# A change to a kernel

A Trainium2 kernel in raw Bass. Each change is traced through the code before it is run; then its result is given, and at the end why.

## The kernel

This version passes the check below. Parts that the changes do not touch are left out, as marked.

~~~python
import concourse.bass as bass
from concourse import mybir
from contextlib import ExitStack
F32 = mybir.dt.float32
FP16 = mybir.dt.float16
I32 = mybir.dt.int32
U32 = mybir.dt.uint32
ALU = mybir.AluOpType
ACT = mybir.ActivationFunctionType
AX = mybir.AxisListType
ds = bass.ds
def graph_layer_kernel(nc, x, src, dst, W0, b0, W1, b1, W2, b2, Wf, bf, Wqkv, Wout, gamma,
                       U_i, V_i, b_i, U_f, V_f, b_f, U_c, V_c, b_c, U_o, V_o, b_o, out):
    P = nc.NUM_PARTITIONS
    N, D = x.shape
    E = src.shape[0]
    KH = D // P
    NT = -(-N // P)
    NP = NT * P
    LAST = N - (NT - 1) * P
    HEADS, DH = 8, 32
    SCALE = DH ** -0.5
    EPS = 1e-5
    LAYERS = 3
    G, GR = 4, 32
    UG, SU = 6, 3
    BG = UG * SU
    NG = BG * (-(-N // (BG * G)))
    NU = NG // UG
    ND = NG * G
    US = NT * G
    ET = -(-E // P)
    EL = E - (ET - 1) * P
    ER = (E - P) // GR + 2
    EB = -(-ER // P)
    NGP = -(-NG // 64) * 64
    HG = NGP // 2
    CW = 512
    CHUNKS = [(c, min(CW, ND - c)) for c in range(0, ND, CW)]
    CH, L, UN = 32, 80, 8
    USED = -(-N // L)
    WARM = 3
    SKIP = UN
    COARSE = 7 * UN
    TOL = 2.0 ** -15
    TC = 4
    GW = KH * CH
    assert CH * L == NP and (NT - 2) % 3 == 0
    y_dram = nc.dram_tensor("y_dram", (NP, 2 * D), FP16, kind="Internal").ap()
    ctx = ExitStack()
    with ctx:
        def sb(name, shape, dt):
            return ctx.enter_context(nc.sbuf_tensor(name, shape, dt))
        def sem(name):
            return ctx.enter_context(nc.semaphore(name))
        ps = [ctx.enter_context(nc.psum_tensor(f"bank{i}", [P, 512], F32)) for i in range(8)]
        X = sb("X", [P, NT, D], F32)
        hT = sb("hT", [P, KH, NP], F32)
        AT = sb("AT", [P, NT, ND], FP16)
        Yp = sb("Yp", [P, NT, 2, D], FP16)
        rz = sb("rz", [P, ND + ND // 2], F32)
        inv = rz[:, 0:ND]
# ... lines 63 to 65 left out
        tmp = sb("tmp", [P, KH, CW], F32)
        ident = sb("ident", [P, P], F32)
        ones_h = sb("ones_h", [P, P], FP16)
        ones_f = sb("ones_f", [P, P], F32)
# ... lines 70 to 75 left out
        flag = sb("flag", [1, 4], I32)
# ... lines 77 to 79 left out
        gen_iota = sb("gen_iota", [P, CW], I32)
        gen_src = sb("gen_src", [P, 1], U32)
        gen_dst = sb("gen_dst", [P, 1], I32)
        gen_col = sb("gen_col", [P, 1], F32)
        norms = sb("norms", [P, 3], F32)
        bound = sb("bound", [P, 3], F32)
        scale = sb("scale", [P, LAYERS, 2], I32)
        scale_f = scale[:, :, :].bitcast(F32)
        expo = sb("expo", [P, 1], I32)
        degree = sb("degree", [1, 4, 8], F32)
        at32 = AT[:, :, :].rearrange("p a b -> p (a b)").bitcast(F32)
        yp32 = Yp[:, :, :, :].rearrange("p a b c -> p (a b c)").bitcast(F32)
        cut = [0]
        def early(n):
            cut[0] += n
            return at32[:, cut[0] - n:cut[0]]
        wqkv = early(KH * 3 * D).rearrange("p (k n) -> p k n", k=KH)
        wout = early(KH * D).rearrange("p (k n) -> p k n", k=KH)
        gam = early(D)
# ... lines 99 to 117 left out
        def build(n32):
            cut2[0] += n32
            assert cut2[0] <= ND + ND // 2
            return rz[:, cut2[0] - n32:cut2[0]]
        onehot_u = build(2 * BG * US // 2).bitcast(FP16).rearrange("p (b g n) -> p b g n", b=2, g=BG)
        onehot_a = build(2 * BG * P // 2).bitcast(FP16).rearrange("p (b g n) -> p b g n", b=2, g=BG)
# ... lines 124 to 130 left out
        inside = sb("inside", [P, NGP], FP16)
# ... lines 132 to 165 left out
        h_hi = st[:, 12 * GW:13 * GW].bitcast(FP16).rearrange("p (b n) -> p b n", b=2)
        h_lo = st[:, 13 * GW:14 * GW].bitcast(FP16).rearrange("p (b n) -> p b n", b=2)
        names = """x_last_loaded wmix_loaded mixvec_loaded edges_loaded bias_loaded
        const_ready iota_ready x_bn x_stat var_done std_done rstd_done xn_ready xt_done xt_copied
        kv_done k_copied kmax_done kmaxb_ready kshift_done kexp_done v_copied v_ones ctx_done
        ctx_den ctx_norm ctx_tr ctx_trc ctxw_done ctxw_copied
        q_done qmax_done qsub_done qexp_done qsum_done qrec_done qn_done qt_done qt_copied
        att_done att_copied att_bn att_stats att_std att_rstd att_n att_added bf_added
        raw_set dve_step first_ready less_done starts_sum start_lo start_ready row_hot edge_fields fields_done
        inside_ready pair_ready hot_ready counts_done counts_stored
        cnt_done inv_a inv_done some_done
        wd_done y_done y_hi y_lo cat_added agg_done u_done t1_done t2_done t3_done h_done
        mean2_done norm_ready norm_sum scale_ready
        std2_done rstd2_done x2_bn x2_stat xn2_ready xt2_done xt2_copied
        u_loaded v_loaded gb_loaded g_done g_stored g_wrap v_hi v_lo st_init
        cg_done ci_done co_done gg_done gi_done go_done hc_done c_done tc_done hhi_done h_f32
        hlo_done end_diff end_total end_max end_tr end_flag shift_c noted
        gen_cols gen_hots gen_used y_stored gen_iota_ready graph_flag
        scan_done ht_done y_added out_stored warm_done""".split()
        S = {n: sem(n) for n in names}
# ... lines 186 to 191 left out
        XT = -(-(NT - 1) // (LAYERS + 1))
        ST, FT = 8, 12
        block = ctx.enter_context(nc.Block())
        def col(t):
            return slice(t * P, (t + 1) * P)
        NC = len(CHUNKS)
        def degree_bank(c):
            return ps[(4 + c) % 8]
        def edge_tiles(eng, body):
            body(0, P, True, False)
            with eng.Fori(1, ET - 1) as t:
                body(t, P, False, False)
            body(ET - 1, EL, False, True)
# ... lines 205 to 228 left out
        TW = TC * L
        def gate_input_order(transpose, gates):
            t = 0
            for s in range(-1, NP // TW):
                while t < min(NT, -(-(s + 2) * TW // P)):
                    transpose(t)
                    t += 1
                if s >= 0:
                    gates(s)
# ... lines 238 to 340 left out
                def body(t, rows, first, last):
                    n = p * ET + t
                    pool.wait_ge(S["gen_used"], n + 1)
                    if rows == P:
                        s_, d_ = src[ds(t * P, P)], dst[ds(t * P, P)]
                    else:
                        s_, d_ = src[(ET - 1) * P:E], dst[(ET - 1) * P:E]
                    pool.dma_start(gen_src[0:rows, :], s_.bitcast(U32).rearrange("(p o) -> p o", o=1)) \
                        .then_inc(S["gen_edges", p // NC], 16)
                    pool.dma_start(gen_dst[0:rows, :], d_.rearrange("(p o) -> p o", o=1)) \
                        .then_inc(S["gen_edges", p // NC], 16)
                    if gather:
                        pool.wait_ge(S["gen_edges", p // NC], (t + (p % NC * ET + 1)) * 32)
                        pool.sem_inc(S["noted"], 1)
                        nc.gpsimd.indirect_dma_start(
                            out=gen_rows[0:rows, :], out_offset=None, in_=y_dram[:, :],
                            in_offset=bass.IndirectOffsetOnAxis(ap=gen_src[0:rows, 0:1], axis=0)) \
                            .then_inc(S["gen_gathered", p // NC], 16)
# ... lines 359 to 374 left out
            def transposed_copies(done, copied, dest):
                for t in range(NT):
                    act.wait_ge(S[done], t + 1)
                    nc.scalar.copy(dest[:, :, col(t)], ps[t % 2][:, 0:D].rearrange("p (k n) -> p k n", k=KH)) \
                        .then_inc(S[copied], 1)
# ... lines 380 to 414 left out
            def first_parts(l):
                act.wait_ge(S["scale_ready"], l + 1)
                for t in range(NT):
                    n = l * NT + t
                    act.wait_ge(S["y_done"], n + 1)
                    nc.scalar.activation(Yp[:, t, 0, :], ps[t % 2][:, 0:D], ACT.Identity,
                                         scale=scale_f[:, l, 0:1]).then_inc(S["y_hi"], 1)
# ... lines 422 to 440 left out
            def copy_transposed(t):
                act.wait_ge(S["xt2_done"], t + 1)
                nc.scalar.copy(hT[:, :, col(t)], ps[4 + t % 2][:, 0:D].rearrange("p (k n) -> p k n", k=KH)) \
                    .then_inc(S["xt2_copied"], 1)
            def store_gates(s):
                for b in range(3 * KH):
                    n = s * 3 * KH + b
                    act.wait_ge(S["g_done"], n + 1)
                    dest = xg[:, 0:L, b * CH + TC * s:b * CH + TC * s + TC].rearrange("p t c -> p c t")
                    nc.scalar.activation(dest, ps[n % 4][:, 0:TW].rearrange("p (c t) -> p c t", c=TC),
                                         ACT.Identity, bias=gcol[:, b // KH, b % KH:b % KH + 1]) \
                        .then_inc(S["g_stored"], 1)
# ... lines 453 to 472 left out
        def _(dve):
# ... lines 474 to 477 left out
            nc.vector.memset(v1[:, :, :, P:P + 1], 1.0).then_inc(S["v_ones"], 1)
            def norm_stats(data, ready, done, stats):
                for t in range(NT):
                    ready(t)
                    if t >= 2:
                        dve.wait_ge(S[stats], t - 1)
                    nc.vector.bn_stats(bn6[:, t % 2, :], data[:, t, :]).then_inc(S[done], 1)
                    dve.wait_ge(S[done], t + 1)
                    nc.vector.bn_aggr(stat[:, t, :], bn6[:, t % 2, :]).then_inc(S[stats], 1)
                dve.wait_ge(S[stats], NT)
            def x_ready(t):
                if t % XT == 0 and t < NT - 1:
                    dve.wait_ge(S["x_loaded", t // XT], 16)
                if t == NT - 1:
                    dve.wait_ge(S["x_last_loaded"], 16)
            norm_stats(X, x_ready, "x_bn", "x_stat")
            nc.vector.tensor_scalar(mean[:, :], stat[:, :, 1], EPS, None, ALU.add).then_inc(S["var_done"], 1)
            dve.wait_ge(S["std_done"], 1)
            nc.vector.reciprocal(rstd[:, :], rstd[:, :]).then_inc(S["rstd_done"], 1)
            dve.wait_ge(S["rstd_done"], 1)
            for t in range(NT):
                if t >= 2:
                    dve.wait_ge(S["xt_done"], t - 1)
                nc.vector.tensor_scalar(xn[:, t % 2], X[:, t, :], stat[:, t, 0:1], rstd[:, t:t + 1],
                                        ALU.subtract, ALU.mult).then_inc(S["xn_ready"], 1)
            done = [0]
            log_p, log_g = P.bit_length() - 1, G.bit_length() - 1
            def step(ins):
                done[0] += 1
                ins.then_inc(S["dve_step"], 1)
                dve.wait_ge(S["dve_step"], done[0])
            def rows_below():
                dve.wait_ge(S["edges_loaded"], 96)
                nc.vector.tensor_copy(first[:, :], draw[:, :, 0]).then_inc(S["first_ready"], 1)
                dve.wait_ge(S["first_ready"], 1)
                dve.wait_ge(S["iota_ready"], 12)
                for b in range(EB):
                    nc.vector.tensor_scalar(less[:, b, :], begin[:, :], first[:, b:b + 1], None, ALU.is_gt) \
                        .then_inc(S["less_done"], 1)
            def source_fields():
                nc.vector.tensor_scalar(f_i, sraw, log_p, log_g, ALU.arith_shift_right, ALU.arith_shift_left) \
                    .then_inc(S["edge_fields"], 1)
                nc.vector.tensor_scalar(f_j, draw, G - 1, None, ALU.bitwise_and).then_inc(S["edge_fields"], 1)
                dve.wait_ge(S["edge_fields"], 2)
                nc.vector.tensor_tensor(f_i, f_i, f_j, ALU.bitwise_or).then_inc(S["edge_fields"], 1)
                dve.wait_ge(S["edge_fields"], 3)
                nc.vector.tensor_copy(edge_u, f_i).then_inc(S["edge_fields"], 1)
            def other_fields():
                nc.vector.tensor_scalar(sraw, sraw, P - 1, None, ALU.bitwise_and).then_inc(S["edge_fields"], 1)
                nc.vector.tensor_scalar(draw, draw, log_g, None, ALU.arith_shift_right).then_inc(S["edge_fields"], 1)
                dve.wait_ge(S["edge_fields"], 6)
                nc.vector.tensor_copy(edge_a, sraw).then_inc(S["edge_fields"], 1)
                nc.vector.tensor_copy(edge_g, draw).then_inc(S["edge_fields"], 1)
            def start_rows():
                dve.wait_ge(S["starts_sum"], 1)
                for h in range(2):
                    nc.vector.tensor_scalar(start[:, h * HG:(h + 1) * HG], ps[h][:, 0:HG], -1.0, 0.0,
                                            ALU.add, ALU.max).then_inc(S["start_ready"], 1)
                dve.wait_ge(S["start_ready"], 2)
                for b in range(EB):
                    nc.vector.tensor_scalar(less[:, b, :], start[:, :], row_no[:, b:b + 1], None, ALU.is_equal) \
                        .then_inc(S["row_hot"], 1)
            def window_pairs():
                dve.wait_ge(S["fields_done"], 3)
                for h in range(2):
                    g_ = slice(h * HG, (h + 1) * HG)
                    nc.vector.tensor_tensor(inside[:, g_], ps[6 + h][:, 0:HG], group[:, g_], ALU.is_equal) \
                        .then_inc(S["inside_ready"], 1)
                for h in range(2):
                    g_ = slice(h * HG, (h + 1) * HG)
                    nc.vector.tensor_copy(pair_u[:, g_, :], ps[h][:, 0:HG].unsqueeze(2).to_broadcast([P, HG, 2])) \
                        .then_inc(S["pair_ready"], 1)
                dve.wait_ge(S["inside_ready"], 2)
                for h in range(2):
                    g_ = slice(h * HG, (h + 1) * HG)
                    nc.vector.scalar_tensor_tensor(out=pair_a[:, g_, :],
                                                   in0=ps[4 + h][:, 0:HG].unsqueeze(2).to_broadcast([P, HG, 2]),
                                                   scalar=1.0,
                                                   in1=inside[:, g_].unsqueeze(2).to_broadcast([P, HG, 2]),
                                                   op0=ALU.add, op1=ALU.mult).then_inc(S["pair_ready"], 1)
            def weight_norms(l):
                dve.wait_ge(S["wd_loaded", l], 16)
                dve.wait_ge(S["wcat_loaded", l], 16)
                lower, d_ = Wcat[:, l % 2, :, 0:D], Wd[:, l % 2]
                nc.vector.tensor_tensor(d_, d_, lower, ALU.subtract).then_inc(S["wd_done"], 1)
                dve.wait_ge(S["wd_done"], l + 1)
                square = tmp[:, 0, 0:KH * D] if l == 0 else squares
                sq = square.rearrange("p (k n) -> p k n", k=KH)
                for i, w_ in enumerate((d_, lower)):
                    step(nc.vector.tensor_tensor(sq, w_, w_, ALU.mult))
                    step(nc.vector.tensor_reduce(norms[:, i:i + 1], sq, AX.XY, ALU.add))
                step(nc.vector.tensor_tensor(square[:, 0:KH], bcol[:, l, :], bcol[:, l, :], ALU.mult))
                nc.vector.tensor_reduce(norms[:, 2:3], square[:, 0:KH], AX.X, ALU.add) \
                    .then_inc(S["norm_ready"], 1)
            def set_scale(l):
                dve.wait_ge(S["norm_sum"], l + 1)
                total = ps[1][:, 0:3]
                step(nc.vector.tensor_tensor(bound[:, 1:2], bound[:, 0:1], total[:, 1:2], ALU.mult))
                step(nc.vector.tensor_scalar(expo[:, :], bound[:, 1:2].bitcast(I32), 23, None,
                                             ALU.arith_shift_right))
                step(nc.vector.tensor_scalar(expo[:, :], expo[:, :], -125.0, None, ALU.add))
                step(nc.vector.tensor_scalar(expo[:, :], expo[:, :], 1, None, ALU.arith_shift_right))
                step(nc.vector.tensor_scalar(expo[:, :], expo[:, :], -1.0, 15.0 + 127.0, ALU.mult, ALU.add))
                step(nc.vector.tensor_scalar(expo[:, :], expo[:, :], 127.0, None, ALU.min))
                step(nc.vector.tensor_scalar(scale[:, l, 0:1], expo[:, :], 23, None, ALU.arith_shift_left))
                step(nc.vector.tensor_scalar(expo[:, :], expo[:, :], -1.0, 254.0, ALU.mult, ALU.add))
                step(nc.vector.tensor_scalar(scale[:, l, 1:2], expo[:, :], 23, None, ALU.arith_shift_left))
                step(nc.vector.tensor_copy(norms[:, :], total))
                step(nc.vector.tensor_tensor(bound[:, 1:2], norms[:, 0:1], norms[:, 1:2], ALU.add))
                step(nc.vector.tensor_tensor(bound[:, 1:2], bound[:, 1:2], bound[:, 0:1], ALU.mult))
                step(nc.vector.tensor_scalar(bound[:, 1:2], bound[:, 1:2], 2.0, None, ALU.mult))
                step(nc.vector.tensor_tensor(bound[:, 0:1], bound[:, 1:2], norms[:, 2:3], ALU.add))
                step(nc.vector.tensor_scalar(bound[:, 0:1], bound[:, 0:1], 2.0, None, ALU.mult))
                nc.vector.tensor_scalar(bound[:, 0:1], bound[:, 0:1], 1.0, None, ALU.mult) \
                    .then_inc(S["scale_ready"], 1)
# ... lines 593 to 603 left out
                    other_fields()
                if t == ST + 2:
                    start_rows()
                if t == FT + 4:
                    window_pairs()
            dve.wait_ge(S["bias_loaded"], 48)
            step(nc.vector.memset(bound[:, :], float(D)))
            weight_norms(0)
            set_scale(0)
            dve.wait_ge(S["kmaxb_ready"], 1)
            for t in range(NT):
                rows = LAST if t == NT - 1 else P
                if t >= 2:
                    dve.wait_ge(S["kexp_done"], t - 1)
                nc.vector.tensor_tensor(kshift[0:rows, t % 2], kraw[0:rows, t, :], kmaxb[0:rows],
                                        ALU.subtract).then_inc(S["kshift_done"], 1)
            dve.wait_ge(S["ctx_done"], NT)
            dve.wait_ge(S["iota_ready"], 5)
            for k in range(KH):
                nc.vector.reciprocal(den[:, 2 * k:2 * k + 1], ps[2 + k][:, P:P + 1]).then_inc(S["ctx_den"], 1)
                dve.wait_ge(S["ctx_den"], 2 * k + 1)
                nc.vector.tensor_scalar(den[:, 2 * k + 1:2 * k + 2], den[:, 2 * k:2 * k + 1], SCALE, None,
                                        ALU.mult).then_inc(S["ctx_den"], 1)
                dve.wait_ge(S["ctx_den"], 2 * k + 2)
                nc.vector.scalar_tensor_tensor(out=ctxn[:, k, :], in0=ps[2 + k][:, 0:P],
                                               scalar=den[:, 2 * k + 1:2 * k + 2], in1=hmask,
                                               op0=ALU.mult, op1=ALU.mult).then_inc(S["ctx_norm"], 1)
            def heads(ap):
                return ap.rearrange("p (h c) -> p h c", c=DH)
            def spread(ap):
                return ap.unsqueeze(2).to_broadcast([P, HEADS, DH])
            for t in range(NT + 3):
# ... lines 636 to 650 left out
                if was:
                    dve.wait_ge(S["qsum_done"], t)
                    nc.vector.reciprocal(qmx[:, c, 2, :], qmx[:, c, 1, :]).then_inc(S["qrec_done"], 1)
                if t >= 3:
                    dve.wait_ge(S["att_copied"], t - 2)
# ... lines 656 to 658 left out
                if was:
# ... lines 660 to 662 left out
                    nc.vector.tensor_tensor(heads(qn[:, c]), heads(qs[:, c]), spread(qmx[:, c, 2, :]),
                                            ALU.mult).then_inc(S["qn_done"], 1)
                if t >= 3:
                    dve.wait_ge(S["att_bn"], t - 2)
# ... lines 667 to 669 left out
            dve.wait_ge(S["att_std"], 1)
            nc.vector.reciprocal(rstd[:, :], rstd[:, :]).then_inc(S["att_rstd"], 1)
            dve.wait_ge(S["att_rstd"], 1)
            dve.wait_ge(S["bf_added"], 1)
            def second_part(l, t):
                n = l * NT + t
                if l < LAYERS:
                    dve.wait_ge(S["y_hi"], n + 1)
                    nc.vector.scalar_tensor_tensor(out=Yp[:, t, 1, :], in0=ps[t % 2][:, 0:D],
                                                   scalar=scale_f[:, l, 0:1], in1=Yp[:, t, 0, :],
                                                   op0=ALU.mult, op1=ALU.subtract).then_inc(S["y_lo"], 1)
                else:
                    dve.wait_ge(S["y_done"], n + 1)
# ... lines 683 to 694 left out
            for t in range(NT + 1):
# ... lines 696 to 699 left out
                if t:
                    dve.wait_ge(S["att_n"], t)
                    nc.vector.scalar_tensor_tensor(out=X[:, t - 1, :], in0=att[:, t - 1, :],
                                                   scalar=rstd[:, t - 1:t], in1=X[:, t - 1, :],
                                                   op0=ALU.mult, op1=ALU.add).then_inc(S["att_added"], 1)
                    second_part(0, t - 1)
            def halves(ap, count):
                return ap.rearrange("p (n o) -> p n o", o=2).unsqueeze(1).to_broadcast([P, BG, count, 2])
            dve.wait_ge(S["pair_ready"], 4)
            for n in range(NG // BG):
                if n >= 2:
                    dve.wait_ge(S["counts_done"], (n - 1) * SU)
                g_ = slice(n * BG, (n + 1) * BG)
                for hot, iota, pair, w in ((onehot_u, iota_u, pair_u, US), (onehot_a, iota_a, pair_a, P)):
                    nc.vector.tensor_tensor(hot[:, n % 2].rearrange("p g (n o) -> p g n o", o=2),
                                            halves(iota[:, :], w // 2),
                                            pair[:, g_, :].unsqueeze(2).to_broadcast([P, BG, w // 2, 2]),
                                            ALU.is_equal).then_inc(S["hot_ready"], 1)
            def bounds(c, n):
                c0, w = CHUNKS[c]
                dve.wait_ge(S["cnt_done"], n)
                nc.vector.tensor_scalar(tmp[:, c % 2, 0:w], degree_bank(c)[:, 0:w], 1.0, None, ALU.max) \
                    .then_inc(S["inv_a"], 1)
                nc.vector.tensor_scalar(some[:, c0:c0 + w], degree_bank(c)[:, 0:w], 1.0, None, ALU.min) \
                    .then_inc(S["some_done"], 1)
            def inverse(c, n):
                c0, w = CHUNKS[c]
                dve.wait_ge(S["inv_a"], n)
                nc.vector.reciprocal(inv[:, c0:c0 + w], tmp[:, c % 2, 0:w]).then_inc(S["inv_done"], 1)
            for c, (c0, w) in enumerate(CHUNKS):
                bank = degree_bank(c)[0:1, 0:w]
                dve.wait_ge(S["cnt_done"], c + 1)
                for row, op in enumerate((ALU.add, ALU.max)):
                    nc.vector.tensor_reduce(degree[:, row, c:c + 1], bank, AX.X, op).then_inc(S["dve_step"], 1)
            done[0] += 2 * NC
            dve.wait_ge(S["dve_step"], done[0])
            step(nc.vector.tensor_reduce(degree[:, 2, 0:1], degree[:, 0, 0:NC], AX.X, ALU.add))
            step(nc.vector.tensor_reduce(degree[:, 2, 1:2], degree[:, 1, 0:NC], AX.X, ALU.max))
            step(nc.vector.tensor_scalar(degree[:, 2, 2:3], degree[:, 2, 0:1], float(E), None, ALU.is_equal))
            step(nc.vector.tensor_scalar(degree[:, 2, 3:4], degree[:, 2, 1:2], 2048.0, None, ALU.is_lt))
            nc.vector.tensor_tensor(flag[0:1, 1:2], degree[:, 2, 2:3], degree[:, 2, 3:4], ALU.mult) \
                .then_inc(S["graph_flag"], 1)
            for c in range(NC):
                bounds(c, c + 1)
                inverse(c, c + 1)
            def hot_rows(p):
                c0, w = CHUNKS[p % NC]
                def body(t, rows, first, last):
                    n = p * ET + t
                    dve.wait_ge(S["gen_edges", p // NC], (t + (p % NC * ET + 1)) * 32)
                    nc.vector.tensor_scalar(gen_col[0:rows, :], gen_dst[0:rows, :], -float(c0), None, ALU.add) \
                        .then_inc(S["gen_cols"], 1)
                    dve.wait_ge(S["gen_cols"], n + 1)
                    nc.vector.tensor_scalar(gen_hot[0:rows, 0:w], gen_iota[0:rows, 0:w], gen_col[0:rows, 0:1],
                                            None, ALU.is_equal).then_inc(S["gen_hots"], 1)
                edge_tiles(dve, body)
            for l in range(LAYERS + 1):
# ... lines 757 to 760 left out
                    break
                if l == 0:
                    dve.wait_ge(S["graph_flag"], 1)
                    exact = dve.value_load(flag[0:1, 1:2], min_val=0, max_val=1)
                    with dve.If(exact < 1):
                        dve.wait_ge(S["gen_iota_ready"], 1)
                        for c in range(NC):
                            hot_rows(c)
                            bounds(c, NC + c + 1)
                            inverse(c, NC + c + 1)
                        dve.wait_ge(S["inv_done"], 2 * NC)
                        dve.nop()
                    dve.nop()
                dve.wait_ge(S["inv_done"], len(CHUNKS))
                for c, (c0, w) in enumerate(CHUNKS):
                    m = l * len(CHUNKS) + c
                    with dve.If(exact < 1):
                        hot_rows(NC + m)
                        dve.nop()
                    dve.wait_ge(S["agg_done"], m + 1)
                    if c:
                        dve.wait_ge(S["h_done"], m * KH)
                    else:
                        dve.wait_ge(S["y_lo"], (l + 1) * NT)
                    for k in range(KH):
                        nc.vector.scalar_tensor_tensor(
                            out=tmp[:, k, 0:w], in0=ps[(2 if c % 2 == 0 else 6) + k][:, 0:w],
                            scalar=scale_f[:, l, 1:2], in1=inv[:, c0:c0 + w], op0=ALU.mult, op1=ALU.mult) \
                            .then_inc(S["t1_done"], 1)
                    dve.wait_ge(S["u_done"], m + 1)
                    for k in range(KH):
                        dve.wait_ge(S["t1_done"], m * KH + k + 1)
                        nc.vector.tensor_tensor(tmp[:, k, 0:w], tmp[:, k, 0:w], ps[4 + k][:, 0:w],
                                                ALU.add).then_inc(S["t2_done"], 1)
                    for k in range(KH):
                        dve.wait_ge(S["t2_done"], m * KH + k + 1)
                        nc.vector.scalar_tensor_tensor(out=tmp[:, k, 0:w], in0=tmp[:, k, 0:w],
                                                       scalar=bcol[:, l, k:k + 1], in1=some[:, c0:c0 + w],
                                                       op0=ALU.add, op1=ALU.mult).then_inc(S["t3_done"], 1)
                    if l + 1 < LAYERS and c == 1:
                        weight_norms(l + 1)
                    if l + 1 < LAYERS and c == 2:
                        set_scale(l + 1)
            dve.wait_ge(S["x2_stat"], NT)
            nc.vector.tensor_scalar(mean[:, :], stat[:, :, 1], EPS, None, ALU.add).then_inc(S["mean2_done"], 1)
            dve.wait_ge(S["std2_done"], 1)
            nc.vector.reciprocal(rstd[:, :], rstd[:, :]).then_inc(S["rstd2_done"], 1)
            dve.wait_ge(S["rstd2_done"], 1)
            for t in range(NT):
                if t >= 2:
                    dve.wait_ge(S["xt2_done"], t - 1)
                nc.vector.tensor_scalar(xn2[:, t % 2], X[:, t, :], stat[:, t, 0:1], rstd[:, t:t + 1],
                                        ALU.subtract, ALU.mult).then_inc(S["xn2_ready"], 1)
            dve.wait_ge(S["v_loaded"], 48)
            nc.vector.tensor_copy(Vhi, Vraw).then_inc(S["v_hi"], 1)
# ... lines 816 to 827 left out
            def kc(ap):
                return ap.rearrange("p (k c) -> p k c", k=KH)
            before = hist[:, :, 0:CH * L].rearrange("p k (c t) -> p k c t", t=L)
            behind = hist[:, :, 1:CH * L + 1].rearrange("p k (c t) -> p k c t", t=L)
            def steps(r, first, end, full):
                with dve.Fori(first // UN, end // UN) as j:
                    n = r * L + j * UN - SKIP
                    for u in range(UN):
# ... lines 836 to 842 left out
                        nc.vector.tensor_tensor_scan(pairs[:, new].rearrange("p n o -> p (n o)"),
                                                     factors.rearrange("p n o -> p (n o)"),
                                                     terms.rearrange("p n o -> p (n o)"),
                                                     0.0, ALU.mult, ALU.add).then_inc(S["c_done"], 1)
                        dve.wait_ge(S["tc_done"], n + (u + 1))
                        nc.vector.tensor_tensor(h_hi[:, new], go, tc, ALU.mult) \
# ... lines 849 to 854 left out
            def after(r, look):
# ... lines 856 to 858 left out
                if look is not None:
# ... lines 860 to 864 left out
                    nc.vector.tensor_reduce(moved[:, 0:1], diff[:, :, :, 1:USED], AX.XYZ, ALU.max,
                                            apply_absolute_value=True).then_inc(S["end_max"], 1)
                    dve.wait_ge(S["end_tr"], look)
                    nc.vector.tensor_reduce(warm[:, 0:1], ps[6][0:1, 0:P], AX.X, ALU.max) \
# ... lines 869 to 888 left out
        def _(pe):
            def transposes(ready, done, copied, src_):
                for t in range(NT):
                    pe.wait_ge(S[ready], t + 1)
                    if t >= 2:
                        pe.wait_ge(S[copied], t - 1)
                    for k in range(KH):
                        ins = nc.tensor.transpose(ps[t % 2][:, col(k)], src_[:, t % 2, col(k)], ident[:, :])
                    ins.then_inc(S[done], 1)
            pe.wait_ge(S["iota_ready"], 10)
            transposes("xn_ready", "xt_done", "xt_copied", xn)
            def node_product(bank, t, w, off=0):
                for k in range(KH):
                    ins = nc.tensor.matmul(bank[:, off:off + w.shape[2]], hT[:, k, col(t)], w[:, k, :],
                                           start=(k == 0), stop=(k == KH - 1))
                return ins
            def sum_norms(l):
                pe.wait_ge(S["norm_ready"], l + 1)
                nc.tensor.matmul(ps[1][:, 0:3], ones_f[:, :], norms[:, :], start=True, stop=True) \
                    .then_inc(S["norm_sum"], 1)
# ... lines 909 to 927 left out
                                ins = nc.tensor.matmul(ps[bank + h][:, 0:HG], f[:, b, :],
                                                       less[:, b, h * HG:(h + 1) * HG],
                                                       start=(b == 0), stop=(b == EB - 1))
                        ins.then_inc(S["fields_done"], 1)
            def q_product(t):
                if t >= 2:
                    pe.wait_ge(S["qsub_done"], t - 1)
                node_product(ps[t % 2], t, wqkv[:, :, 0:D]).then_inc(S["q_done"], 1)
            pe.wait_ge(S["pair_ready"], 4)
            sum_norms(0)
            q_product(0)
            pe.wait_ge(S["scale_ready"], 1)
            q_product(1)
            pe.wait_ge(S["v_copied"], NT)
            pe.wait_ge(S["v_ones"], 1)
            for t in range(NT):
                rows = LAST if t == NT - 1 else P
                pe.wait_ge(S["kexp_done"], t + 1)
                for k in range(KH):
                    ins = nc.tensor.matmul(ps[2 + k][:, 0:P + 1], kexp[0:rows, t % 2, col(k)],
                                           v1[0:rows, t, k, :], start=(t == 0), stop=(t == NT - 1))
# ... lines 949 to 978 left out
            def y_tiles(l):
                if l < LAYERS:
                    pe.wait_ge(S["wcat_loaded", l], 16)
                pe.wait_ge(S["wf_loaded", l], 16)
                if l < LAYERS:
                    pe.wait_ge(S["scale_ready"], l + 1)
                for t in range(NT):
                    n = l * NT + t
                    if l and t * P % CW == 0:
                        pe.wait_ge(S["h_done"], ((l - 1) * NC + t * P // CW + 1) * KH)
                    if n >= 2:
                        pe.wait_ge(S["cat_added"], n - 1)
                    if l < LAYERS:
                        ins = node_product(ps[t % 2], t, Wcat[:, l % 2, :, :])
                    else:
                        ins = node_product(ps[t % 2], t, Wcat[:, l % 2, :, D:2 * D], D)
                    ins.then_inc(S["y_done"], 1)
            pe.wait_ge(S["qsub_done"], NT)
            y_tiles(0)
            for n in range(NU):
                if n % SU == 0:
                    pe.wait_ge(S["hot_ready"], 2 * (n // SU + 1))
                if n >= 4:
                    pe.wait_ge(S["counts_stored"], n - 3)
                for i in range(UG):
                    g = n % SU * UG + i
                    ins = nc.tensor.matmul(ps[n % 4][:, i * US:(i + 1) * US], onehot_a[:, n // SU % 2, g, :],
                                           onehot_u[:, n // SU % 2, g, :], start=True, stop=True)
                ins.then_inc(S["counts_done"], 1)
            def degrees(c):
                c0, w = CHUNKS[c]
                for s in range(NT):
                    ins = nc.tensor.matmul(degree_bank(c)[:, 0:w], ones_h[:, :], AT[:, s, c0:c0 + w],
                                           start=(s == 0), stop=(s == NT - 1))
                ins.then_inc(S["cnt_done"], 1)
            def edge_products(p, outs):
                w = CHUNKS[p % NC][1]
                def body(t, rows, first, last):
                    n = p * ET + t
                    pe.wait_ge(S["gen_hots"], n + 1)
                    if p >= NC:
                        pe.wait_ge(S["gen_gathered", p // NC], (t + (p % NC * ET + 1)) * 16)
                    for i, (bank, lhs, begin, end) in enumerate(outs):
                        ins = nc.tensor.matmul(bank[:, 0:w], lhs[0:rows], gen_hot[0:rows, 0:w],
                                               start=first and begin, stop=last and end)
                    ins.then_inc(S["gen_used"], 1)
                edge_tiles(pe, body)
            pe.wait_ge(S["counts_stored"], NU)
            for c in range(NC):
                degrees(c)
            for l in range(LAYERS + 1):
                if l:
                    y_tiles(l)
                if l == LAYERS:
                    break
                if l == 0:
                    pe.wait_ge(S["graph_flag"], 1)
                    exact = pe.value_load(flag[0:1, 1:2], min_val=0, max_val=1)
                    with pe.If(exact < 1):
                        pe.sem_inc(S["gen_used"], 1)
                        pe.wait_ge(S["some_done"], NC)
                        for c in range(NC):
                            edge_products(c, [(degree_bank(c), ones_h, True, True)])
                            pe.drain().then_inc(S["cnt_done"], 1)
                        pe.wait_ge(S["some_done"], 2 * NC)
                        pe.drain()
                    pe.nop()
                pe.wait_ge(S["y_lo"], (l + 1) * NT)
                pe.wait_ge(S["wd_done"], l + 1)
                for c, (c0, w) in enumerate(CHUNKS):
# ... lines 1049 to 1052 left out
                    def block_products(s, start, stop):
                        for part in range(2):
                            for k in range(KH):
                                lhs = Yp[:, ds(s, 1), part, col(k)].rearrange("p s n -> p (s n)")
                                rhs = AT[:, ds(s, 1), c0:c0 + w].rearrange("p s n -> p (s n)")
                                ins = nc.tensor.matmul(ps[base + k][:, 0:w], lhs, rhs,
                                                       start=start and part == 0, stop=stop and part == 1)
                        return ins
                    with pe.If(exact > 0):
                        block_products(0, True, False)
                        with pe.Fori(0, (NT - 2) // 3) as j:
                            for s in range(1, 4):
                                block_products(j * 3 + s, False, False)
                        block_products(NT - 1, False, True).then_inc(S["agg_done"], 1)
                    with pe.Else():
                        edge_products(NC + m, [(ps[base + k], gen_rows[:, part * D + k * P:part * D + (k + 1) * P],
# ... lines 1069 to 1072 left out
                    else:
                        pe.wait_ge(S["some_done"], NC)
                    for k in range(KH):
                        for h in range(KH):
# ... lines 1077 to 1081 left out
            def transpose(t):
                pe.wait_ge(S["xn2_ready"], t + 1)
                if t >= 2:
                    pe.wait_ge(S["xt2_copied"], t - 1)
                for k in range(KH):
                    ins = nc.tensor.transpose(ps[4 + t % 2][:, col(k)], xn2[:, t % 2, col(k)], ident[:, :])
                ins.then_inc(S["xt2_done"], 1)
            def gate_products(s):
                pe.wait_ge(S["xt2_copied"], min(NT, -(-(s + 1) * TW // P)))
                if s == 0:
                    pe.wait_ge(S["u_loaded"], 48)
                for b in range(3 * KH):
                    n = s * 3 * KH + b
                    if n >= 4:
                        pe.wait_ge(S["g_stored"], n - 3)
                    for k in range(KH):
                        ins = nc.tensor.matmul(ps[n % 4][:, 0:TW], Ucat[:, k, col(b)],
                                               hT[:, k, s * TW:(s + 1) * TW], start=(k == 0), stop=(k == KH - 1))
                    ins.then_inc(S["g_done"], 1)
# ... lines 1101 to 1103 left out
            def preload(u, t):
                row = xg[:, ds(t, 1), :].rearrange("p t n -> p (t n)")
                for g in range(3):
                    nc.tensor.matmul(ps[2 * g + u % 2][:, 0:GW], ident[:, :], row[:, g * GW:(g + 1) * GW],
                                     start=True, stop=False, skip_group_check=True)
            def steps(r, first, end, full):
                with pe.Fori(first // UN, end // UN) as j:
                    nh = r * (L + 1) + j * UN - SKIP
                    for u in range(UN):
                        def add(b, h, weights, last=False):
                            bank, o = ps[b // KH * 2 + u % 2], b % KH * CH
                            for k in range(KH):
                                for i, w in enumerate(weights):
                                    ins = nc.tensor.matmul(bank[:, o:o + CH], w[:, k, col(b)],
                                                           h[:, u % 2, k * CH:(k + 1) * CH], start=False,
                                                           stop=last and k == KH - 1, skip_group_check=True)
                            return ins
                        pe.wait_ge(S["hhi_done"], nh + (u + 1))
                        if not full:
                            for pair, done in (((2, 3), "cg_done"), ((0, 1), "ci_done"), ((4, 5), "co_done")):
                                if done == "co_done":
                                    pe.wait_ge(S["hlo_done"], nh + (u + 1))
                                for b in pair:
                                    ins = add(b, h_hi, (Vhi,), True)
                                ins.then_inc(S[done], 1)
                            preload(u + 1, j * UN + (u + 1))
                            continue
# ... lines 1131 to 1142 left out
            def after(r, look):
                if look is not None:
                    pe.wait_ge(S["end_max"], look)
                    nc.tensor.transpose(ps[6][0:1, 0:P], moved[:, 0:1], ident[:, :]).then_inc(S["end_tr"], 1)
# ... lines 1147 to 1156 left out
_INS = ["x", "src", "dst", "L0_gnn_W0", "L0_gnn_b0", "L0_gnn_W1", "L0_gnn_b1", "L0_gnn_W2", "L0_gnn_b2",
# ... lines 1158 to 1160 left out
def kernel(**inputs):
# ... lines 1162 to 1166 left out
    for name in _INS:
        a = np.ascontiguousarray(inputs[name])
        arrays[f"in_{name}"] = a
        args.append(nc.dram_tensor(f"in_{name}", a.shape, mybir.dt.from_np(a.dtype), kind="ExternalInput").ap())
    out = nc.dram_tensor("out", inputs["x"].shape, F32, kind="ExternalOutput").ap()
# ... lines 1172 to 1175 left out
~~~

## The check

Each version is built for the chip and then run in the instruction-level simulator with its race detector on. The run must end, and the outputs must be finite and agree with the reference within bounds. A version can fail by a data race, a semaphore race, a deadlock, NaN or inf, wrong values, a read of memory that it has not written, or a refusal by the build. The simulator fills memory that was never written with NaN and refuses most reads of bytes that still belong to an earlier tile.

## Change 1, to the kernel above

~~~diff
--- before.py
+++ after.py
@@ -86,7 +86,7 @@
         scale = sb("scale", [P, LAYERS, 2], I32)
         scale_f = scale[:, :, :].bitcast(F32)
         expo = sb("expo", [P, 1], I32)
-        degree = sb("degree", [1, 4, 8], F32)
+        counted = sb("counted", [P, 2], F32)
         at32 = AT[:, :, :].rearrange("p a b -> p (a b)").bitcast(F32)
         yp32 = Yp[:, :, :, :].rearrange("p a b c -> p (a b c)").bitcast(F32)
         cut = [0]
@@ -172,7 +172,7 @@
         q_done qmax_done qsub_done qexp_done qsum_done qrec_done qn_done qt_done qt_copied
         att_done att_copied att_bn att_stats att_std att_rstd att_n att_added bf_added
         raw_set dve_step first_ready less_done starts_sum start_lo start_ready row_hot edge_fields fields_done
-        inside_ready pair_ready hot_ready counts_done counts_stored
+        inside_ready inside_sum counted_all pair_ready hot_ready counts_done counts_stored
         cnt_done inv_a inv_done some_done
         wd_done y_done y_hi y_lo cat_added agg_done u_done t1_done t2_done t3_done h_done
         mean2_done norm_ready norm_sum scale_ready
@@ -548,6 +548,7 @@
                     nc.vector.tensor_copy(pair_u[:, g_, :], ps[h][:, 0:HG].unsqueeze(2).to_broadcast([P, HG, 2])) \
                         .then_inc(S["pair_ready"], 1)
                 dve.wait_ge(S["inside_ready"], 2)
+                nc.vector.tensor_reduce(counted[:, 0:1], inside[:, :], AX.X, ALU.add).then_inc(S["inside_sum"], 1)
                 for h in range(2):
                     g_ = slice(h * HG, (h + 1) * HG)
                     nc.vector.scalar_tensor_tensor(out=pair_a[:, g_, :],
@@ -610,6 +611,9 @@
             step(nc.vector.memset(bound[:, :], float(D)))
             weight_norms(0)
             set_scale(0)
+            dve.wait_ge(S["counted_all"], 1)
+            step(nc.vector.tensor_scalar(counted[0:1, 1:2], ps[1][0:1, 4:5], float(E), None, ALU.is_equal))
+            nc.vector.tensor_copy(flag[0:1, 1:2], counted[0:1, 1:2]).then_inc(S["graph_flag"], 1)
             dve.wait_ge(S["kmaxb_ready"], 1)
             for t in range(NT):
                 rows = LAST if t == NT - 1 else P
@@ -718,30 +722,17 @@
             def bounds(c, n):
                 c0, w = CHUNKS[c]
                 dve.wait_ge(S["cnt_done"], n)
-                nc.vector.tensor_scalar(tmp[:, c % 2, 0:w], degree_bank(c)[:, 0:w], 1.0, None, ALU.max) \
+                nc.vector.tensor_scalar(inv[:, c0:c0 + w], degree_bank(c)[:, 0:w], 1.0, None, ALU.max) \
                     .then_inc(S["inv_a"], 1)
                 nc.vector.tensor_scalar(some[:, c0:c0 + w], degree_bank(c)[:, 0:w], 1.0, None, ALU.min) \
                     .then_inc(S["some_done"], 1)
-            def inverse(c, n):
+            def inverse(c):
                 c0, w = CHUNKS[c]
-                dve.wait_ge(S["inv_a"], n)
-                nc.vector.reciprocal(inv[:, c0:c0 + w], tmp[:, c % 2, 0:w]).then_inc(S["inv_done"], 1)
-            for c, (c0, w) in enumerate(CHUNKS):
-                bank = degree_bank(c)[0:1, 0:w]
-                dve.wait_ge(S["cnt_done"], c + 1)
-                for row, op in enumerate((ALU.add, ALU.max)):
-                    nc.vector.tensor_reduce(degree[:, row, c:c + 1], bank, AX.X, op).then_inc(S["dve_step"], 1)
-            done[0] += 2 * NC
-            dve.wait_ge(S["dve_step"], done[0])
-            step(nc.vector.tensor_reduce(degree[:, 2, 0:1], degree[:, 0, 0:NC], AX.X, ALU.add))
-            step(nc.vector.tensor_reduce(degree[:, 2, 1:2], degree[:, 1, 0:NC], AX.X, ALU.max))
-            step(nc.vector.tensor_scalar(degree[:, 2, 2:3], degree[:, 2, 0:1], float(E), None, ALU.is_equal))
-            step(nc.vector.tensor_scalar(degree[:, 2, 3:4], degree[:, 2, 1:2], 2048.0, None, ALU.is_lt))
-            nc.vector.tensor_tensor(flag[0:1, 1:2], degree[:, 2, 2:3], degree[:, 2, 3:4], ALU.mult) \
-                .then_inc(S["graph_flag"], 1)
+                nc.vector.reciprocal(inv[:, c0:c0 + w], inv[:, c0:c0 + w]).then_inc(S["inv_done"], 1)
+            dve.wait_ge(S["counts_done"], NU)
             for c in range(NC):
                 bounds(c, c + 1)
-                inverse(c, c + 1)
+            dve.wait_ge(S["inv_a"], NC)
             def hot_rows(p):
                 c0, w = CHUNKS[p % NC]
                 def body(t, rows, first, last):
@@ -767,17 +758,19 @@
                         for c in range(NC):
                             hot_rows(c)
                             bounds(c, NC + c + 1)
-                            inverse(c, NC + c + 1)
-                        dve.wait_ge(S["inv_done"], 2 * NC)
+                        dve.wait_ge(S["inv_a"], 2 * NC)
                         dve.nop()
                     dve.nop()
-                dve.wait_ge(S["inv_done"], len(CHUNKS))
+                    inverse(0)
+                    inverse(1)
                 for c, (c0, w) in enumerate(CHUNKS):
                     m = l * len(CHUNKS) + c
                     with dve.If(exact < 1):
                         hot_rows(NC + m)
                         dve.nop()
                     dve.wait_ge(S["agg_done"], m + 1)
+                    if l == 0:
+                        dve.wait_ge(S["inv_done"], c + 1)
                     if c:
                         dve.wait_ge(S["h_done"], m * KH)
                     else:
@@ -797,6 +790,8 @@
                         nc.vector.scalar_tensor_tensor(out=tmp[:, k, 0:w], in0=tmp[:, k, 0:w],
                                                        scalar=bcol[:, l, k:k + 1], in1=some[:, c0:c0 + w],
                                                        op0=ALU.add, op1=ALU.mult).then_inc(S["t3_done"], 1)
+                    if l == 0 and c + 2 < NC:
+                        inverse(c + 2)
                     if l + 1 < LAYERS and c == 1:
                         weight_norms(l + 1)
                     if l + 1 < LAYERS and c == 2:
@@ -934,8 +929,12 @@
                     pe.wait_ge(S["qsub_done"], t - 1)
                 node_product(ps[t % 2], t, wqkv[:, :, 0:D]).then_inc(S["q_done"], 1)
             pe.wait_ge(S["pair_ready"], 4)
+            pe.wait_ge(S["inside_sum"], 1)
             sum_norms(0)
+            nc.tensor.matmul(ps[1][:, 4:5], ones_f[:, :], counted[:, 0:1], start=True, stop=True) \
+                .then_inc(S["counted_all"], 1)
             q_product(0)
+            pe.wait_ge(S["graph_flag"], 1)
             pe.wait_ge(S["scale_ready"], 1)
             q_product(1)
             pe.wait_ge(S["v_copied"], NT)
@@ -995,16 +994,6 @@
                     ins.then_inc(S["y_done"], 1)
             pe.wait_ge(S["qsub_done"], NT)
             y_tiles(0)
-            for n in range(NU):
-                if n % SU == 0:
-                    pe.wait_ge(S["hot_ready"], 2 * (n // SU + 1))
-                if n >= 4:
-                    pe.wait_ge(S["counts_stored"], n - 3)
-                for i in range(UG):
-                    g = n % SU * UG + i
-                    ins = nc.tensor.matmul(ps[n % 4][:, i * US:(i + 1) * US], onehot_a[:, n // SU % 2, g, :],
-                                           onehot_u[:, n // SU % 2, g, :], start=True, stop=True)
-                ins.then_inc(S["counts_done"], 1)
             def degrees(c):
                 c0, w = CHUNKS[c]
                 for s in range(NT):
@@ -1023,9 +1012,22 @@
                                                start=first and begin, stop=last and end)
                     ins.then_inc(S["gen_used"], 1)
                 edge_tiles(pe, body)
+            for n in range(NU):
+                if n % SU == 0:
+                    pe.wait_ge(S["hot_ready"], 2 * (n // SU + 1))
+                if n >= 4:
+                    pe.wait_ge(S["counts_stored"], n - 3)
+                for i in range(UG):
+                    g = n % SU * UG + i
+                    ins = nc.tensor.matmul(ps[n % 4][:, i * US:(i + 1) * US], onehot_a[:, n // SU % 2, g, :],
+                                           onehot_u[:, n // SU % 2, g, :], start=True, stop=True)
+                ins.then_inc(S["counts_done"], 1)
+                for c in range(NC - 1):
+                    if n == -(-(CHUNKS[c][0] + CW) // (UG * G)) + 3:
+                        pe.wait_ge(S["counts_stored"], n - 3)
+                        degrees(c)
             pe.wait_ge(S["counts_stored"], NU)
-            for c in range(NC):
-                degrees(c)
+            degrees(NC - 1)
             for l in range(LAYERS + 1):
                 if l:
                     y_tiles(l)
~~~

### Trace

1. The hunks, in order.
- `degree` gives way to `counted` [P,2] F32.
- Semaphores `inside_sum` and `counted_all` are added.
- `window_pairs` gains a `tensor_reduce` of `inside` into `counted[:, 0:1]`.
- DVE, after `set_scale(0)`: reads `ps[1][0:1, 4:5]`, compares with E, copies to `flag`, increments `graph_flag`.
- `bounds` writes `inv` directly; `inverse` works in place; the degree reductions go; waits on `counts_done` NU and `inv_a` NC arrive.
- Fallback waits `inv_a` 2*NC; `inverse(0)` and `inverse(1)` follow; `inv_done` is waited per chunk; `inverse(c + 2)` sits in the loop.
- PE: waits `inside_sum`, adds a matmul into `ps[1][:, 4:5]`, and waits `graph_flag` before `q_product(1)`.
- PE: the count loop moves below and interleaves `degrees(0..NC-2)`.

2. Sizes. `CH * L == NP` gives NP=2560, NT=20, US=80. N is not printed; with N=2500 as an example, NG=18*35=630, ND=2520, NU=105, NGP=640, HG=320, NC=5 (last chunk 472 wide). Degree banks are 4,5,6,7,0.

3. Names and operands. `counted` column 0 is written by DVE on all partitions before PE passes `inside_sum` 1. The reduce follows `wait_ge(inside_ready, 2)`, so both halves of `inside` are complete. It reads fp16 ones and zeros and writes fp32. The matmul is fp32 by fp32, contraction 128, M=128, N=1, into PSUM: legal. Column 1 is written through `step`, which waits, before the copy into int32 `flag`. No operand lacks a writer.

4. Does the new total mean the same? Each group looks at one window of 128 distinct edge positions, so the sum equals E only when every edge is inside its own window. Groups 630..639 are now summed too. A padding row is picked only where `begin > first`; a value v < 4g has v>>2 < g, so it would not match g if its row is filled with one value and `begin` is 4g. The fill lines are left out. The dropped test `< 2048` guarded fp16 exactness; a window holds at most 128 edges, so a count cannot exceed 128. Sums up to 640*128=81920 are exact in fp32.

5. Interleaved degrees. With 24 columns per unit:
- c=0 fires at n=22+3=25 after `counts_stored` 22: 528 columns, at least 512.
- c=1 at 46 has 43 units: 1032 columns, at least 1024.
- c=2 at 67 has 64 units: 1536.
- c=3 at 89 has 86 units: 2064, at least 2048.

All are below 105. Chunk 4 uses bank 0 after `counts_stored` NU. Counts use banks 0..3 and early degrees 4..7, so no bank is shared. Attention use of 4..7 ended before: `hot_ready` is issued on DVE after its attention loops, whose waits run through `att_copied`. `cnt_done` still counts 1..5 in chunk order.

6. The overlay of `inv`. `onehot_u` and `onehot_a` lie in `rz`, and so does `inv`. Could `bounds(0)` overwrite a one-hot still being read, now that `cnt_done` 1 comes at unit 25? `dve.wait_ge(S["counts_done"], NU)` stands first, so all 105 units have consumed them. The hot instructions on DVE, which read the iotas and pairs, completed too, since those units needed `hot_ready`.

7. In-place inverse. `inv_a` NC orders the maxima before `inverse`; in the fallback, `inv_a` 2*NC does. Chunk 0 needs `inv_done` 1 and chunk 1 needs 2, both issued ahead. After chunk 0 comes `inverse(2)`, then (3), then (4); chunk 4 waits 5. Each wait has its increment earlier on the same queue, so no cycle appears. Later layers have already observed 5.

8. `step` arithmetic. The removed reductions incremented `dve_step` 2*NC times, and the removed `done[0] += 2 * NC` matched them. The one new `step` counts itself. Values stay consistent.

9. Deadlock at the early flag. PE waits `pair_ready` 4 and `inside_sum` 1, both from `window_pairs`, issued before `weight_norms(0)`. It then performs `sum_norms(0)`, the count matmul and `q_product(0)`, then waits `graph_flag`. DVE needs `norm_sum` and `counted_all`, both issued by PE before that wait. This closes. `q_product(1)`, which overwrites bank 1, comes after DVE has read column 4.

10. Bank 1 between `sum_norms(0)` and the new matmul. PE issues
`matmul(ps[1][:, 0:3], ...).then_inc(norm_sum)` and next `matmul(ps[1][:, 4:5], ...).then_inc(counted_all)`, with no wait between them. DVE in `set_scale(0)` does `wait_ge(norm_sum, 1)` and then reads `total[:, 1:2]`, which is `ps[1][:, 1:2]`; later `tensor_copy(norms, total)` reads `ps[1][:, 0:3]`.
Is the second matmul ordered against these reads? DVE waits `counted_all` only after the whole of `set_scale(0)`. PE waits for nothing from DVE until `graph_flag`, which follows the matmul. Neither side closes the pair: the new PE write and the DVE reads are unordered.

11. Do separate columns save it? Columns 0:3 and 4:5 do not overlap in bytes, and start=True clears only has_written bits, so the norms survive as data. However, the Trainium skill's page "PSUM — Partial Sum Buffer" says a TensorE write and a VectorE read on one bank and quadrant collide even at disjoint columns, and that the guard must be by bank. Both accesses cover all four quadrants of bank 1. Before the change, PE's next write there was `q_product(1)`, behind `scale_ready`; the intervening `q_product(0)` uses bank 0. The conflict is therefore new.

12. How close are they in time? PE starts the one-column matmul right behind the first, while DVE starts after the semaphore arrives. The write may finish before the read starts, but that is timing, not an ordering. The later `tensor_copy` comes many steps afterwards and would rarely overlap; the first `step` is the near one.

13. Remaining places. Aggregation for chunk 1 writes banks 6 and 7. The printed part shows `some_done` NC awaited before a U product, but its guard and lines 1049 to 1052 are left out. Other readers of `flag`, and part of `load_edges`, are unseen; nothing rests on them.

14. Weighing. Values, the overlay, counts and waits hold up. The one open item is the unordered bank 1 pair, new PE write against the first DVE read in `set_scale(0)`. It is met early, before any other candidate. A checker that orders PSUM by bank should report it; one that compares only bytes or actual overlap might let it through. The forecast is a PSUM bank conflict.

Verdict before the run: it fails with a data race (chance of passing: 36 in 100).

### Result

The version failed with a data race.

~~~text
PsumBankConflict: PSUM bank conflict (core 0): DVE READ(bank1) and the earlier PE WRITE(bank1) both use PSUM bank 1, partitions 0-31, and nothing orders them: the earlier instruction is PE instruction #170 and engine DVE is only synchronized with PE instructions through #169.
Prior Instruction I-5936 :  PE Matmult out=[dt.float32@bank1_set+4:[[512, 128], [1, 1]]] in=[dt.float32@counted_set:[[2, 128], [1, 1]], dt.float32@ones_f_set:[[128, 128], [1, 128]]] start_tensor_calc=True stop_tensor_calc=True tile_size=(128, 128) tile_position=(0, 0)  update:S[counted_all]++1
Current Instruction I-2605 : DVE TensorTensor wait:S[norm_sum]>=1 out=[dt.float32@bound_set+1:[[3, 128], [1, 1]]] in=[dt.float32@bound_set:[[3, 128], [1, 1]], dt.float32@bank1_set+1:[[512, 128], [1, 1]]] op=AluOpType.mult  update:S[dve_step]++1
~~~

## Trying a fix

Step 10 found it: PE #170 is the `counted_all` matmul, writing bank 1 at column 4. I-2605 is the first `step` of `set_scale(0)`; its `norm_sum` >= 1 covers PE only through #169. Issuing the count matmul before `sum_norms(0)` puts both writes behind that wait.

~~~diff
--- before.py
+++ after.py
@@ -931,7 +931,8 @@
             pe.wait_ge(S["pair_ready"], 4)
             pe.wait_ge(S["inside_sum"], 1)
-            sum_norms(0)
+            pe.wait_ge(S["norm_ready"], 1)
             nc.tensor.matmul(ps[1][:, 4:5], ones_f[:, :], counted[:, 0:1], start=True, stop=True) \
                 .then_inc(S["counted_all"], 1)
+            sum_norms(0)
             q_product(0)
             pe.wait_ge(S["graph_flag"], 1)
~~~

PE finishes matmuls in order, so `norm_sum` 1 now covers both bank 1 writes, and `graph_flag` still holds back `q_product(1)`. The `norm_ready` wait keeps the first write no earlier than before the change. It closes no cycle, because DVE reaches that increment without either sum. No space or count changes. The remaining risk is a hidden fault in the early degrees, the in-place inverse or the total over padding groups, partly resting on left-out lines. Chance of passing: 80 in 100.

The patched version passed the check.

The pass confirms that putting the count matmul before `sum_norms(0)` orders both bank 1 writes ahead of the VectorE reads; the patched version was not run on a chip. It cures the fault and keeps the whole change. The first read in `set_scale(0)` now also waits for the count matmul. The added `norm_ready` wait was not tested apart from the reordering, so its need is not proven.

## Why change 1 failed

The deciding rule, from the Trainium skill's page "PSUM — Partial Sum Buffer", is to guard PSUM by bank and quadrant, not by address. Before the change `scale_ready` stood between the reads of bank 1 in `set_scale(0)` and the next write to that bank. A chip could be harmed as well (not run): an overlap raises `PSUM_COLLISION` and readers mostly get wrong data. Whether the two overlap depends on timing.

The trace in hindsight. The forecast was right. Step 10 decided it, and step 11 supplied the bank rule and the old protection by `scale_ready`. Recounted: `degrees` fires at units 25, 46, 67 and 89 with 22, 43, 64 and 86 units stored, and `inverse(4)` comes after chunk 2, before chunk 4 waits for 5. The unit numbers hold for the example N of 2500 in step 2, which is a guess within NT = 20. Step 4's reading of padding groups rests on left-out fill lines. Step 12's remark on timing was not tested. The result settles that the checker objects at disjoint columns. The patched version keeps the overlay, the early degrees and the in-place inverse, and its pass settles those doubts for the simulator and the drawn inputs only; whether those inputs take the fallback branch is not printed.

To carry over. When a matmul is added into a PSUM bank that another engine also reads or writes, check that each of those accesses that shares a quadrant with the new write is ordered against it, even at disjoint columns. A wait for the first product's semaphore does not cover a second product issued after it.
